# A change to a kernel

A Trainium2 kernel in raw Bass. Each change is traced through the code before it is run; then its result is given, and at the end why.

## The inputs

From the reference program:

~~~python
kernel_name = 'mk_macaron_d2_jaxref_r4_a55e92'
~~~

The reference program's inputs, by name, type and shape:

~~~text
L0_attn_x: float32 [8, 1024, 256]
L0_attn_W_qkv: float32 [256, 768]
L0_attn_W_o: float32 [256, 256]
L0_ffn_W_r: float32 [256, 256]
L0_ffn_W_k: float32 [256, 256]
L0_ffn_W_v: float32 [256, 256]
L0_ffn_mu_r: float32 [256]
L0_ffn_mu_k: float32 [256]
L1_attn_Wq: float32 [256, 256]
L1_attn_Wk: float32 [256, 256]
L1_attn_Wv: float32 [256, 256]
L1_attn_Wo: float32 [256, 256]
L1_ffn_W: float32 [256, 256]
L1_ffn_Wp: float32 [64, 256]
L1_ffn_bp: float32 [64]
L1_ffn_sim: float32 [64, 4]
L1_ffn_temp: float32 [1]
L1_ffn_Wd0: float32 [1, 256]
L1_ffn_Wu0: float32 [256, 1]
L1_ffn_Wd1: float32 [2, 256]
L1_ffn_Wu1: float32 [256, 2]
L1_ffn_Wd2: float32 [4, 256]
L1_ffn_Wu2: float32 [256, 4]
L1_ffn_Wd3: float32 [8, 256]
L1_ffn_Wu3: float32 [256, 8]
~~~

## The kernel

This version passes the check below. Parts that the changes do not touch are left out, as marked.

~~~python
import math
from contextlib import ExitStack
import numpy as np
import concourse.bass as bass
from concourse import mybir
F32 = mybir.dt.float32
F32R = mybir.dt.float32r
I32 = mybir.dt.int32
BF16 = mybir.dt.bfloat16
ALU = mybir.AluOpType
ACT = mybir.ActivationFunctionType
AX = mybir.AxisListType.X
P = 128
B, T, D = 8, 1024, 256
NB = B
H, DK = 16, 16
# ... lines 17 to 19 left out
CH = 512
NC = T // CH
# ... lines 22 to 33 left out
TERMS = 4
MROW = TERMS * DK
SROWS = MROW + 2
# ... lines 37 to 39 left out
NSLOT = 5
# ... lines 41 to 47 left out
def macaron(nc, a, out):
    ctx = ExitStack()
    with ctx:
# ... lines 51 to 75 left out
        xnT = [sb(f"xnT{c}", [P, KT, PAD + CH])[:] for c in range(NC)]
        stq = [sb(f"stq{i}", [P, 2, T], F32R)[:] for i in range(NSLOT)]
        stk = [sb(f"stk{i}", [P, 2, T], F32R)[:] for i in range(NSLOT)]
        vsm = sb("vsm", [P, NT, VW + DK])
        pexp = sb("pexp", [P, NPX, 2, CH])
        ypv = sb("ypv", [P, NC, CH])
# ... lines 82 to 105 left out
        qT = ar(0, KT, CH)
# ... lines 107 to 109 left out
        khT = ar(16, KT, CH)
# ... lines 111 to 114 left out
        scm = ar(27, G, CH)
        xmA = ar(35, 2, KT, D)
        kact = xmA
        xmB = ar(39, 2, KT, D)
        th = xmB
        xns = ar(35, 4, D)
        vst = ar(39, 4, H, VP)
        projb = [ar(43.5, 4, PROJ), ar(24, 4, PROJ)]
        psq = [ar(44.5, 4, PROJ), ar(25, 4, PROJ)]
        dgT = [ar(44.5, 4, P), ar(25, 4, P)]
        ropet = ar(0, 4, T)
        ra = ar(16, 2, CH)
        rb = ar(20, 2, CH)
        rhi = ar(24, 2, CH)
        rlo = ar(28, 2, CH)
        xnsq = ar(16, 4, D)
        yG = [ar(0, 4, D), ar(4, 4, D)]
        xnsG = yG
        yT1 = [ar(16, KT, CH), ar(20, KT, CH)]
        xnTG = yT1
        xt = ar(27, NC, 4, D)
        raw = ar(0, 8, KT, D)
        rawp = ar(18, D)
        rawd = ar(19, D)
        rawu = ar(20, KT, 4, HP)
        rsim = ar(22, 16, NE)
        rbp = ar(23, P)
        kmean = ar(24, KT, H)
        ones = ar(25, P)
        bank = [ctx.enter_context(nc.psum_tensor(f"bank{i}", [P, 2 * CH], F32)) for i in range(4)]
        def ps(i, n=1):
            return bank[i // 2][:, (i % 2) * CH:(i % 2) * CH + n * CH]
        mm = nc.tensor.matmul
        w_in, w_mem, w_pool, w_norm = sem("w_in"), sem("w_mem"), sem("w_pool"), sem("w_norm")
        w_x = [sem("w_x0"), sem("w_x1")]
        w_tr, w_cp, w_dve, w_act, w_ps2 = sem("w_tr"), sem("w_cp"), sem("w_dve"), sem("w_act"), sem("w_ps2")
        rope_d = nc.inline_tensor(rope_table(), name="rope_table").ap()
        q_d = nc.dram_tensor("q_halves", (NB * 4 * P, T), F32).ap()
        k_d = nc.dram_tensor("k_halves", (NB * 4 * P, T), F32).ap()
        v_d = nc.dram_tensor("v_rows", (NB * T, VW), F32).ap()
        y_d = nc.dram_tensor("y_rows", (NB * T, D), F32).ap()
        x_d = nc.dram_tensor("x_rows", (NB * T, D), F32).ap()
        zero_d = nc.inline_tensor(np.zeros((2, 2 * T), np.float32), name="zero_rows").ap()
        NLOAD = 8 + 1 + 1 + 1 + NE * 5 + 2 + 1 + 3
        with nc.allow_non_contiguous_dma(reason="small weights, once"), nc.Block() as block:
            @block.sync
            def _(sp):
                n = 0
                def load(dst, src):
                    nonlocal n
                    sp.dma_start(dst, src).then_inc(w_in, 16)
                    n += 1
                sp.wait_ge(w_mem, 2)
                for i, w in enumerate((a["L0_ffn_W_r"], a["L0_ffn_W_k"], a["L0_ffn_W_v"], a["L1_attn_Wq"], a["L1_attn_Wk"],
                                       a["L1_attn_Wv"], a["L1_ffn_W"], a["L1_attn_Wo"])):
                    load(raw[:, i], w.rearrange("(k p) c -> p k c", p=P))
                load(wqkv[:], a["L0_attn_W_qkv"].rearrange("(k p) c -> p k c", p=P))
                load(wo0[:], a["L0_attn_W_o"].rearrange("(k p) c -> p k c", p=P))
                load(rawp[0:PROJ], a["L1_ffn_Wp"])
                r0 = 0
                for e, r in enumerate(RANKS):
                    load(rawd[r0:r0 + r], a[f"L1_ffn_Wd{e}"])
                    for j in range(4):
                        load(rawu[:, :, j, r0:r0 + r], a[f"L1_ffn_Wu{e}"].rearrange("(k p) r -> p k r", p=P))
                    r0 += r
                for m, w in enumerate((a["L0_ffn_mu_k"], a["L0_ffn_mu_r"])):
                    load(mu[:, m, 0, :], w.rearrange("(k p) -> p k", p=P))
                load(bpb[:], a["L1_ffn_bp"].partition_broadcast(P))
                load(rsim[0:PROJ, 0], a["L1_ffn_sim"])
                load(rsim[0:PROJ, 1, 0:1], a["L1_ffn_temp"].partition_broadcast(PROJ))
                load(rsim[0:PROJ, 2, 0:1], a["L1_ffn_bp"].rearrange("(p o) -> p o", o=1))
                assert n == NLOAD, n
                for c in range(NC):
                    sp.dma_start(x[:, 4 * c:4 * c + 4], a["L0_attn_x"][0].rearrange("(t p) c -> p t c", p=P)[:, 4 * c:4 * c + 4]).then_inc(w_x[c], 16)
            @block.gpsimd
            def _(pool):
                nc.gpsimd.memset(rawu[:], 0.0).then_inc(w_mem, 1)
                nc.gpsimd.memset(rawd[:], 0.0).then_inc(w_mem, 1)
                for t, v in ((ident, 0.0), (identb, 0.0), (maskneg, 0.0), (mask01, 1.0), (hmask, 1.0), (ones, 1.0)):
                    nc.gpsimd.memset(t[:], v).then_inc(w_pool, 1)
                nc.gpsimd.memset(xnT[0][:, :, 0:PAD], 0.0)
                nc.gpsimd.memset(zcol[:], 0.0)
                nc.gpsimd.memset(vsm[:, :, VW:VW + DK], 0.0)
                nc.gpsimd.memset(mhalf[:], -0.5)
                for e in range(NE):
                    nc.gpsimd.memset(first[:, e:e + 1], float(NE - e))
                pool.wait_ge(w_pool, 6)
                def select(t, op, fill, base, pattern, cm):
                    return nc.gpsimd.affine_select(out=t, in_=t, compare_op=op, fill=fill, base=base,
                                                   pattern=pattern, channel_multiplier=cm)
                select(ident[:], ALU.not_equal, 1.0, 0, [[-1, P]], 1).then_inc(w_pool, 1)
                select(identb[:], ALU.not_equal, 1.0, 0, [[-1, P]], 1).then_inc(w_pool, 1)
                select(maskneg[:], ALU.is_ge, MASKED, 0, [[-1, P]], 1).then_inc(w_pool, 1)
                select(mask01[:], ALU.is_ge, 0.0, 0, [[1, P]], -1).then_inc(w_pool, 1)
                select(hmask[:], ALU.is_ge, 0.0, 0, [[-DK, H // KT]], 1).then_inc(w_pool, 1)
                pool.wait_ge(w_pool, 11)
                select(hmask[:], ALU.is_ge, 0.0, DK - 1, [[DK, H // KT]], -1).then_inc(w_pool, 1)
                pool.wait_ge(w_dve, 4)
                nc.gpsimd.tensor_scalar(rsim[0:PROJ, 5], rsim[0:PROJ, 5], 1e-24, None, ALU.max).then_inc(w_norm, 1)
                pool.wait_ge(w_norm, 1)
                nc.gpsimd.tensor_tensor(rsim[0:PROJ, 5], rsim[0:PROJ, 5], mhalf[0:PROJ, 0:NE], ALU.pow).then_inc(w_norm, 1)
            @block.tensor
            def _(pe):
                pe.wait_ge(w_in, 16 * NLOAD)
                pe.wait_ge(w_pool, 7)
                for m in range(7):
                    for k in range(KT):
                        for o in range(KT):
                            src = raw[:, m, o, k * P:(k + 1) * P]
                            last = nc.tensor.transpose(ps(m)[:, k * D + o * P:k * D + (o + 1) * P], src, ident[:])
                    last.then_inc(w_tr, 1)
                for k in range(KT):
                    nc.tensor.transpose(ps(7)[:, k * PROJ:(k + 1) * PROJ], rawp[0:PROJ, k * P:(k + 1) * P],
                                        ident[0:PROJ, 0:PROJ])
                    nc.tensor.transpose(ps(7)[:, 128 + 16 * k:144 + 16 * k], rawd[0:16, k * P:(k + 1) * P],
                                        ident[0:16, 0:16])
                    last = nc.tensor.transpose(ps(7)[:, 160 + k * P:160 + (k + 1) * P],
                                               rawu[:, k].rearrange("p j r -> p (j r)"), ident[:])
                last.then_inc(w_tr, 1)
                pe.wait_ge(w_cp, 2)
                for k in range(KT):
                    for o in range(KT):
                        last = nc.tensor.transpose(ps(0)[:, k * D + o * P:k * D + (o + 1) * P], raw[:, 7, o, k * P:(k + 1) * P],
                                                   ident[:])
                last.then_inc(w_tr, 1)
                pe.wait_ge(w_dve, 3)
                pe.wait_ge(w_cp, 5)
                mm(ps(2)[0:PROJ, 0:NE], ones[0:PROJ, 0:PROJ], rsim[0:PROJ, 3], start=True, stop=True).then_inc(w_ps2, 1)
                pe.wait_ge(w_dve, 7)
                for k in range(KT):
                    mm(ps(3)[:, 8 * k:8 * k + NE], rawp[0:PROJ, k * P:(k + 1) * P], rsim[0:PROJ, 6], start=True, stop=True)
                mm(ps(4)[:, 0:NE], rbp[0:PROJ, :], rsim[0:PROJ, 6], start=True, stop=True).then_inc(w_ps2, 1)
            @block.scalar
            def _(act):
                act.wait_ge(w_dve, 2)
                nc.scalar.activation(rsim[0:PROJ, 4, 0:1], rsim[0:PROJ, 4, 1:2], ACT.Exp).then_inc(w_act, 1)
            @block.vector
            def _(dve):
                dve.wait_ge(w_in, 16 * NLOAD)
                nc.vector.tensor_scalar(mu[:, :, 1, :], mu[:, :, 0, :], -1.0, 1.0, ALU.mult, ALU.add).then_inc(w_dve, 1)
                nc.vector.tensor_scalar(rsim[0:PROJ, 4, 1:2], rsim[0:PROJ, 1, 0:1], math.log(1.0 / 0.01), None,
                                        ALU.min).then_inc(w_dve, 1)
                nc.vector.tensor_tensor(rsim[0:PROJ, 3], rsim[0:PROJ, 0], rsim[0:PROJ, 0], ALU.mult).then_inc(w_dve, 1)
                for m, w in enumerate((wr0, wk0, wv0, wq1, wk1, wv1, wf1)):
                    dve.wait_ge(w_tr, m + 1)
                    if m in (3, 4):
                        for k in range(KT):
                            last = nc.vector.tensor_copy(w[:, k].rearrange("p (o i h) -> p o i h", o=2, i=DK // 2),
                                                         ps(m)[:, k * D:(k + 1) * D].rearrange("p (h i o) -> p o i h", o=2, i=DK // 2))
                        last.then_inc(w_cp, 1)
                    else:
                        nc.vector.tensor_copy(w[:].rearrange("p k c -> p (k c)"), ps(m)).then_inc(w_cp, 1)
                dve.wait_ge(w_tr, 8)
                nc.vector.tensor_copy(wroute[:, :, 0:PROJ], ps(7)[:, 0:128].rearrange("p (k c) -> p k c", k=KT))
                nc.vector.tensor_copy(wroute[:, :, PROJ:PROJ + NR], ps(7)[:, 128:160].rearrange("p (k c) -> p k c", k=KT)[:, :, 0:NR])
                nc.vector.tensor_copy(wup[:], ps(7)[:, 160:160 + D])
                dve.wait_ge(w_tr, 9)
                nc.vector.tensor_copy(wo1[:].rearrange("p k c -> p (k c)"), ps(0))
                dve.wait_ge(w_ps2, 1)
                nc.vector.tensor_copy(rsim[0:PROJ, 5], ps(2)[0:PROJ, 0:NE]).then_inc(w_dve, 1)
                dve.wait_ge(w_act, 1)
                dve.wait_ge(w_norm, 2)
                nc.vector.scalar_tensor_tensor(out=rsim[0:PROJ, 7], in0=rsim[0:PROJ, 0], scalar=rsim[0:PROJ, 4, 0:1],
                                               in1=rsim[0:PROJ, 5], op0=ALU.mult, op1=ALU.mult).then_inc(w_dve, 1)
                dve.wait_ge(w_dve, 5)
                nc.vector.tensor_copy(rsim[0:PROJ, 6], rsim[0:PROJ, 7]).then_inc(w_dve, 1)
                dve.wait_ge(w_pool, 12)
                nc.vector.reduce_sum(pmask[:], hmask[:].rearrange("p (i a) -> p a i", a=2), AX)
                nc.vector.tensor_copy(bdmask[:], hmask[:].unsqueeze(2).broadcast_to([P, H // KT, DK]))
                nc.vector.tensor_scalar(rbp[0:PROJ, :], ones[0:PROJ, :], rsim[0:PROJ, 2, 0:1], None, ALU.mult).then_inc(w_dve, 1)
                dve.wait_ge(w_ps2, 2)
                nc.vector.tensor_copy(wroute[:, :, PROJ + NR:RW], ps(3)[:, 0:16].rearrange("p (k c) -> p k c", k=KT)[:, :, 0:NE])
                nc.vector.tensor_copy(bsb[:], ps(4)[:, 0:NE])
                wk = wqkv[:, :, D:2 * D].rearrange("p k (h d) -> p k h d", h=H)
                for k in range(KT):
                    nc.vector.reduce_sum(kmean[:, k], wk[:, k], AX).then_inc(w_dve, 1)
                dve.wait_ge(w_dve, 9)
# ... lines 292 to 297 stand in the diff
        chunk_names = ("mixk mixr mix kact ksq kvar newton qbd vs sel rab rr rhi rlo qkout vone vout xsave xin gin xout "
                       "y_out").split()
        plain_names = ("carry st lz f_full f_free0 f_free1 f_free2 stack0 stack1 stack2 stack3 stack4 mrow0 mrow1 v_in r_full r_used "
                       "mx_comb m_hl t_ps exp_done causal pv_done ypv_done y_rec rope_in").split()
        s = {n: sem(n) for n in plain_names}
        for n in stream_names:
            s[n] = [sem(f"{n}{q}") for q in range(2 * NC)]
        for n in chunk_names:
            s[n] = [sem(f"{n}{c}") for c in range(NC)]
        stack_in = [s[f"stack{i}"] for i in range(NSLOT)]
        max_in = [s["mrow0"], s["mrow1"]]
        f_free = [s[f"f_free{i}"] for i in range(3)]
        tunits = [(c, kb, hp) for c in range(NC) for kb in range(4 * (c + 1)) for hp in range(2)]
        NTU = len(tunits)
        sunits = [(h, qb, k0, min(P * (qb + 1), k0 + CH)) for h in range(G) for qb in range(NT)
                  for k0 in range(0, P * (qb + 1), CH)]
        NSU = len(sunits)
        NU = NTU * NG
        DIAG = [u for u, (c, kb, hp) in enumerate(tunits) if kb >= 4 * c]
        LEAD = 30
        FT = 120
        F_AT = [(FT * b + 4, FT * b + 26) for b in range(NB)]
        SX = 129
        S_END = SX + NU * NB + 8
        CORE_TICKS = {}
        for tick in range(S_END * 5 // 4 + 2):
            if (4 * tick) // 5 != (4 * (tick - 1)) // 5:
                CORE_TICKS[tick] = (4 * tick) // 5
        G_AT = [FT * (b + 3) for b in range(NB - 2)] + [1014, 1134]
        G_AT = [(at, at + 2) for at in G_AT]
        NTICK = G_AT[-1][1] + 30
        score_at = {}
        for n in range(NSU * NG * NB):
            score_at[SX - LEAD + n // 2, n % 2] = divmod(n, NSU)
        max_tr_at = {SX - LEAD + NSU // 2 * (g + 1) + 1: g for g in range(NG * NB)}
        y_tr_at = {}
        for g in range(NG * NB):
            y_tr_at[SX + NTU * g + 11] = (g, 0)
            y_tr_at[SX + NTU * (g + 1) + 3] = (g, 1)
        sums_at = {SX + NTU * g + (10, NTU + 2)[c]: (g, c) for g in range(NG * NB) for c in range(NC)}
        def width(c, kb):
            return CH - max(0, kb - 4 * c) * P
        def slot(g, hp):
            return (2 * g + hp) % NSLOT
        def loads(g, hp):
            return (2 * g + hp) // NSLOT + 1
        def tokens(dram, b, c):
            return dram[b * T + c * CH:b * T + (c + 1) * CH].rearrange("(t p) c -> p t c", p=P)
        x_all = a["L0_attn_x"].rearrange("b t c -> (b t) c")
        out_all = out.rearrange("b t c -> (b t) c")
        def idle(n):
            for _ in range(n):
                yield
        if True:
            with nc.Block() as block:
                ftab = {}
                rtab = {}
                def f_take(*key):
                    n = len(ftab)
                    ftab[key] = n
                    if n >= 3:
                        nc.tensor.wait_ge(f_free[n % 3], n // 3)
                    return ps(5 + n % 3)
                def f_bank(*key):
                    return ps(5 + ftab[key] % 3)
                def f_filled(eng, *key):
                    eng.wait_ge(s["f_full"], ftab[key] + 1)
                def f_freed(*key):
                    return f_free[ftab[key] % 3]
                def f_gone(eng, *key):
                    eng.wait_ge(f_free[ftab[key] % 3], ftab[key] // 3 + 1)
                def r_take(*key):
                    n = len(rtab)
                    rtab[key] = n
                    if n >= 2:
                        nc.tensor.wait_ge(s["r_used"], n - 1)
                    return ps(3 + n % 2)
                def r_bank(*key):
                    return ps(3 + rtab[key] % 2)
                def r_filled(eng, *key):
                    eng.wait_ge(s["r_full"], rtab[key] + 1)
                def xv(q):
                    return xnT[q][:, :, PAD:PAD + CH] if q < NC else xnTG[q - NC]
# ... lines 381 to 416 left out
                def ffn_pe(c, b, f):
                    yield from ln_pe(c, b, 2 * f, xns)
                    yield from idle(2)
                    def gate(h):
                        nc.tensor.wait_ge(s["mix"][c], 8 * b + 4 * f + 2)
                        bk = f_take(c, b, "k", f, h)
                        for m in range(KT):
                            for k in range(KT):
                                last = mm(bk[:, m * D:(m + 1) * D], wk0[:, k, m * P:(m + 1) * P], xmA[:, h, k], start=k == 0,
                                          stop=k == KT - 1)
                        last.then_inc(s["f_full"], 1)
                    def recept(p):
                        nc.tensor.wait_ge(s["mix"][c], 8 * b + 4 * f + 4)
                        bk = f_take(c, b, "r", f, p)
                        for i in range(2):
                            for k in range(KT):
                                last = mm(bk[:, i * D:(i + 1) * D], xmB[:, p, k, i * P:(i + 1) * P], wr0[:, k], start=k == 0,
                                          stop=k == KT - 1)
                        last.then_inc(s["f_full"], 1)
                    def project(p):
                        nc.tensor.wait_ge(s["kact"][c], 4 * b + 2 * f + p + 1)
                        bk = f_take(c, b, "o", f, p)
                        for i in range(2):
                            for k in range(KT):
                                last = mm(bk[:, i * D:(i + 1) * D], kact[:, p, k, i * P:(i + 1) * P], wv0[:, k], start=k == 0,
# ... lines 442 to 456 left out
                def lin_pe(c, b):
# ... lines 458 to 460 left out
                    for m in range(KT):
                        bk = f_take(c, b, "q", m)
                        for k in range(KT):
                            last = mm(bk, wqkv[:, k, m * P:(m + 1) * P], xn[:, k], start=k == 0, stop=k == KT - 1)
                        last.then_inc(s["f_full"], 1)
                        yield
                    for j in range(4):
                        bk = f_take(c, b, "kv", j)
                        for k in range(KT):
                            last = mm(bk, xn[:, k, j * P:(j + 1) * P], wqkv[:, k, D:3 * D], start=k == 0, stop=k == KT - 1)
# ... lines 471 to 480 left out
                    def scores(j, half):
# ... lines 482 to 485 left out
                        for k in range(KT):
                            for i in range(2):
                                rows = slice(HP * (2 * half + i), HP * (2 * half + i + 1))
                                last = mm(bks[i][:, k * D:(k + 1) * D], khT[rows, k, j * P:(j + 1) * P], qbd[rows, j % 2, k],
# ... lines 490 to 492 left out
                    def state(j):
# ... lines 494 to 496 left out
                        bk = f_take(c, b, "st", j)
                        for k in range(KT):
                            last = mm(bk[:, k * P:(k + 1) * P], kh[:, j, k * P:(k + 1) * P],
                                      vlin[:, j, 4 * k:4 * k + 4].rearrange("p q (s d) -> p q s d", d=DK)[:, :, 0:3:2], start=True, stop=True)
                        last.then_inc(s["f_full"], 1)
                    def outputs(j):
                        t = 4 * c + j
                        if t == 1:
                            f_gone(nc.tensor, 0, b, "st", 0)
                        elif t:
                            nc.tensor.wait_ge(s["st"], 6 * b + t - 1)
# ... lines 508 to 512 left out
                        if t:
                            for k in range(KT):
                                mm(bk[:, k * P:(k + 1) * P], ssb[:, (t - 1) % 2, k], qT[:, k, j * P:(j + 1) * P], start=k == 0,
                                   stop=False, skip_group_check=True)
                        vrow = vlin[:, j].rearrange("p q d -> p (q d)")
                        for k in range(KT):
                            for o in range(2):
                                for r in range(G):
                                    at = 3 * DK * (4 * k + r) + DK * o
                                    last = mm(bk[HP * r:HP * (r + 1), k * P:(k + 1) * P], vrow[:, at:at + HP],
# ... lines 523 to 525 left out
                    def project(p):
# ... lines 527 to 529 left out
                        for i in range(2):
                            for k in range(KT):
                                last = mm(bk[:, i * D:(i + 1) * D], yT[:, k, (2 * p + i) * P:(2 * p + i + 1) * P], wo0[:, k],
# ... lines 533 to 551 left out
                def exp_pe(q, b, n):
# ... lines 553 to 557 left out
                    for t in range(4):
                        for k in range(KT):
                            last = mm(bk[:, t * RS:t * RS + RW], xn[:, k, t * P:(t + 1) * P], wroute[:, k], start=k == 0,
                                      stop=k == KT - 1)
                    last.then_inc(s["f_full"], 1)
                    yield from idle(8)
                    nc.tensor.wait_ge(s["es"][q], 17 * b + 17)
                    bk = f_take(q, b, "dgT")
                    for t in range(4):
                        last = nc.tensor.transpose(bk[0:NR, t * P:(t + 1) * P], dg[:, e, t, 0:NR], ident[:])
                    last.then_inc(s["f_full"], 1)
                    yield
                    yield
                    f_gone(nc.tensor, q, b, "dgT")
                    for p in range(2):
                        bk = f_take(q, b, "up", p)
                        for i in range(2):
                            t = 2 * p + i
                            for k in range(KT):
                                mm(bk[:, i * D:(i + 1) * D], xn[:, k, t * P:(t + 1) * P], wf1[:, k], start=k == 0, stop=False)
                            last = mm(bk[:, i * D:(i + 1) * D], dgT[e][0:NR, t], wup[0:NR], start=False, stop=True)
                        last.then_inc(s["f_full"], 1)
                        yield
                    yield
                def qkv_pe(c, b):
                    xn = xv(c)
                    yield from ln_pe(c, b, 4, xnsq)
                    xT_ready(nc.tensor, c, b, 4)
                    def heads(w, qk, m):
                        bk = f_take(c, b, "qk", qk, m)
                        for k in range(KT):
                            last = mm(bk, w[:, k, m * P:(m + 1) * P], xn[:, k], start=k == 0, stop=k == KT - 1)
                        last.then_inc(s["f_full"], 1)
                    for m in range(KT):
                        heads(wq1, 0, m)
                        yield
                    for p in range(2):
                        bk = f_take(c, b, "v1", p)
                        for i in range(2):
                            for k in range(KT):
                                last = mm(bk[:, i * D:(i + 1) * D], xn[:, k, (2 * p + i) * P:(2 * p + i + 1) * P], wv1[:, k],
                                          start=k == 0, stop=k == KT - 1)
                        last.then_inc(s["f_full"], 1)
                        yield
                    for m in range(KT):
                        heads(wk1, 1, m)
                        yield
                    yield from idle(4)
                def front_pe(c, b):
                    yield from ffn_pe(c, b, 0)
                    yield from lin_pe(c, b)
                    yield from ffn_pe(c, b, 1)
                    yield from exp_pe(c, b, 3)
                    yield from qkv_pe(c, b)
                def tail_pe(q, b):
                    c = q - NC
                    yield from idle(4)
                    nc.tensor.wait_ge(s["gin"][c], 32 * b + 32)
                    for k in range(KT):
                        bk = f_take(q, b, "yT", k)
                        for t in range(4):
                            last = nc.tensor.transpose(bk[:, t * P:(t + 1) * P], yG[c][:, t, k * P:(k + 1) * P], ident[:])
                        last.then_inc(s["f_full"], 1)
                    yield
                    yield
                    for k in range(KT):
                        f_gone(nc.tensor, q, b, "yT", k)
                    for p in range(2):
                        bk = f_take(q, b, "so", p)
                        for i in range(2):
                            for k in range(KT):
                                last = mm(bk[:, i * D:(i + 1) * D], yT1[c][:, k, (2 * p + i) * P:(2 * p + i + 1) * P], wo1[:, k],
                                          start=k == 0, stop=k == KT - 1)
                        last.then_inc(s["f_full"], 1)
                        yield
                    yield
                    yield from exp_pe(q, b, 0)
                    yield
                def score(g, i):
                    h, qb, k0, k1 = sunits[i]
                    b_ = slot(g, h // 2)
# ... lines 639 to 645 stand in the diff
                    last.then_inc(s["r_full"], 1)
                def tscore(u):
                    g, i = divmod(u, NTU)
                    c, kb, hp = tunits[i]
                    if i == 0:
                        nc.tensor.wait_ge(max_in[g % 2], 64 * (g // 2 + 1))
                    if u >= 1:
                        nc.tensor.wait_ge(s["exp_done"], u)
# ... lines 654 to 661 stand in the diff
                    c, kb, _ = tunits[i]
                    yu = NC * g + c
                    n = width(c, kb)
                    if g % NG == 0 and kb % 4 == 0:
                        nc.tensor.wait_ge(s["v_in"], 32 * (g // NG) + 16 * (kb // 4 + 1))
                    nc.tensor.wait_ge(s["exp_done"], u + 1)
                    if i in DIAG:
                        nc.tensor.wait_ge(s["causal"], len(DIAG) * g + DIAG.index(i) + 1)
                    if kb == 0 and yu >= 1:
                        nc.tensor.wait_ge(s["ypv_done"], yu)
                    for j in range(G):
                        at = VP * (G * (g % NG) + j)
                        last = mm(ps(2)[HP * j:HP * (j + 1), CH - n:CH], vsm[:, kb, at:at + HP], pexp[:, (u - 1 + j // 2) % NPX, j % 2, 0:n],
                                  start=kb == 0, stop=kb == 4 * c + 3, tile_position=(0, HP * j))
                    last.then_inc(s["pv_done"], 1)
                def core_pe(t, part):
                    u = t - SX
                    if part == 0 and 0 <= u + 1 < NU * NB:
                        tscore(u + 1)
                    if part == 1 and u % 2 and 3 <= u < NU * NB + 2:
                        values(u - 2)
                    if (t, part) in score_at:
                        score(*score_at[t, part])
                    if part == 2 and t in y_tr_at:
                        g, c = y_tr_at[t]
                        nc.tensor.wait_ge(s["ypv_done"], NC * g + c + 1)
                        bk = r_take("y", g, c)
                        for k in range(4):
                            last = nc.tensor.transpose(bk[:, k * P:(k + 1) * P], ypv[:, c, k * P:(k + 1) * P], ident[:])
                        last.then_inc(s["r_full"], 1)
                    if part == 2 and t in max_tr_at:
                        g = max_tr_at[t]
                        nc.tensor.wait_ge(s["mx_comb"], g + 1)
                        bk = r_take("m", g)
                        nc.tensor.transpose(bk[0:G * NT, 0:P], mxa[:, g % 2], ident[:]).then_inc(s["r_full"], 1)
                @block.tensor
                def _(pe):
                    weave(core_pe, front_pe, tail_pe)
                def ln_dve(q, b, n, dst, ready):
                    xs = xq(q)
                    ready()
                    for t in range(4):
                        nc.vector.bn_stats(stats[:, q, t], xs[:, t]).then_inc(s["ln"][q], 1)
                    nc.vector.wait_ge(s["ln"][q], 8 * norms(q, b, n) + 4)
                    for t in range(4):
                        nc.vector.bn_aggr(mv[:, q, t], stats[:, q, t]).then_inc(s["ln"][q], 1)
                    yield
                    yield
                    nc.vector.wait_ge(s["ln"][q], 8 * norms(q, b, n) + 8)
                    nc.vector.wait_ge(s["rs"][q], 2 * norms(q, b, n) + 2)
                    for t in range(4):
                        nc.vector.tensor_scalar(dst[:, t], xs[:, t], mv[:, q, t, 0:1], rstd[:, q, t:t + 1], ALU.subtract,
                                                ALU.mult).then_inc(s["xn"][q], 1)
                    yield
                    yield
                    yield
                def updated(q, b, n):
                    nc.vector.wait_ge(s["xu"][q], 4 * b + n)
                def ffn_dve(c, b, f):
                    def ready():
                        if f:
                            for p in range(2):
                                f_gone(nc.vector, c, b, "lo", p)
                        elif b:
                            nc.vector.wait_ge(s["xin"][c], 16 * b)
                        else:
                            nc.vector.wait_ge(w_x[c], 16)
                    yield from ln_dve(c, b, 2 * f, xns, ready)
                    yield
                    for m, (xm, name) in enumerate(((xmA, "mixk"), (xmB, "mixr"))):
                        for k in range(KT):
                            nc.vector.wait_ge(s[name][c], 4 * b + 2 * f + k + 1)
                            nc.vector.scalar_tensor_tensor(out=xm[:, :, k], in0=xv(c)[:, k].rearrange("p (h t) -> p h t", h=2),
                                                           scalar=mu[:, m, 0, k:k + 1], in1=xm[:, :, k], op0=ALU.mult,
                                                           op1=ALU.add).then_inc(s["mix"][c], 1)
                        yield
                    yield from idle(4)
                    for p in range(2):
                        f_gone(nc.vector, c, b, "r", f, p)
                        f_filled(nc.vector, c, b, "o", f, p)
# ... lines 742 to 764 left out
                def lin_dve(c, b):
# ... lines 766 to 789 left out
                    def state(j):
# ... lines 791 to 793 left out
                        f_filled(nc.vector, c, b, "st", j)
                        if t >= 2:
                            nc.vector.wait_ge(s["st"], 6 * b + t - 1)
                        nc.vector.tensor_tensor(smask if t else ssb[:, 0],
                                                f_bank(c, b, "st", j)[:, 0:D].rearrange("p (k c) -> p k c", k=KT),
                                                bdmask[:].rearrange("p h d -> p (h d)").unsqueeze(1).broadcast_to([P, KT, P]),
                                                ALU.mult).then_inc(f_freed(c, b, "st", j), 1)
# ... lines 801 to 876 left out
                def qkv_dve(c, b):
# ... lines 878 to 881 left out
                    def rope(qk, m):
                        f_filled(nc.vector, c, b, "qk", qk, m)
                        src = f_bank(c, b, "qk", qk, m)
                        cs = slice(c * CH, (c + 1) * CH)
# ... lines 886 to 948 left out
                def core_dve(t, part):
                    if (t, part) in score_at:
                        g, i = score_at[t, part]
                        h, qb, k0, k1 = sunits[i]
                        dst = mxa[:, g % 2, NT * h + qb:NT * h + qb + 1] if k0 == 0 else mxb[:, g % 2, 4 * h + qb - 4:4 * h + qb - 3]
                        r_filled(nc.vector, "s", g, i)
                        nc.vector.reduce_max(dst, r_bank("s", g, i)[:, 0:k1 - k0], AX).then_inc(s["r_used"], 1)
# ... lines 956 to 973 left out
                def ffn_act(c, b, f):
                    yield from ln_act(c, b, 2 * f)
                    xT_ready(nc.scalar, c, b, 2 * f)
                    if c == 0:
# ... lines 978 to 980 left out
                        nc.scalar.copy(xnT[1][:, :, PAD - 1:PAD], xnT[0][:, :, PAD + CH - 1:PAD + CH]).then_inc(s["carry"], 1)
                    else:
                        nc.scalar.wait_ge(s["carry"], 2 * b + f + 1)
                    for k in range(KT):
                        nc.scalar.activation(xmA[:, :, k], xnT[c][:, k, PAD - 1:PAD - 1 + CH].rearrange("p (h t) -> p h t", h=2),
# ... lines 986 to 1123 left out
                def core_act(t, part):
                    u = t - SX
                    if part == 0 and 0 <= u < NU * NB:
                        g, i = divmod(u, NTU)
                        c, kb, hp = tunits[i]
                        n = width(c, kb)
# ... lines 1130 to 1132 left out
                        nc.scalar.activation(pexp[:, u % NPX, :, 0:n], ps(0, 2).rearrange("p (j c) -> p j c", j=2)[:, :, 0:n], ACT.Exp,
                                             scale=DK ** -0.5).then_inc(s["exp_done"], 1)
                    if part == 0 and t in sums_at:
# ... lines 1136 to 1139 left out
                        nc.scalar.copy(ypv[:, c], ps(2)).then_inc(s["ypv_done"], 1)
# ... lines 1141 to 1151 left out
                def ffn_pool(c, b, f):
# ... lines 1153 to 1158 left out
                    for k in range(KT):
                        nc.gpsimd.tensor_scalar(xmB[:, :, k], xnT[c][:, k, PAD - 1:PAD - 1 + CH].rearrange("p (h t) -> p h t", h=2),
# ... lines 1161 to 1163 left out
                def lin_pool(c, b):
# ... lines 1165 to 1192 left out
                    def state(j):
# ... lines 1194 to 1196 left out
                        f_gone(nc.gpsimd, c, b, "st", j)
                        if t >= 2:
                            nc.gpsimd.wait_ge(s["st"], 6 * b + t - 1)
                            f_filled(nc.gpsimd, (t - 1) // 4, b, "y", (t - 1) % 4)
                        else:
                            f_gone(nc.gpsimd, 0, b, "st", 0)
                        nc.gpsimd.tensor_tensor(ssb[:, t % 2], ssb[:, (t - 1) % 2], smask, ALU.add).then_inc(s["st"], 1)
# ... lines 1204 to 1270 left out
                def stack_load(g, hp):
                    b, h = g // NG, G * (g % NG) + 2 * hp
                    b_ = slot(g, hp)
                    nc.sync.dma_start(stq[b_][MROW:SROWS].bitcast(F32).rearrange("p h t -> p (h t)"), zero_d).then_inc(stack_in[b_], 16)
                    qr, kr = (batch_rows(d, b).rearrange("(x h) t -> x (h t)", h=H)[:, T * h:T * (h + 2)] for d in (q_d, k_d))
                    for st, r, src in ((stq[b_], 0, qr[0:2 * DK]), (stk[b_], 0, kr[0:2 * DK]), (stq[b_], 2, qr[0:2 * DK]),
                                       (stk[b_], 2, kr[DK:2 * DK]), (stk[b_], 3, kr[0:DK])):
                        nc.sync.dma_start(st[DK * r:DK * r + src.shape[0]].bitcast(F32).rearrange("p h t -> p (h t)"), src).then_inc(
                            stack_in[b_], 16)
                load_at = {}
                for n in range(2 * NG * NB):
                    at = SX - LEAD + n * NSU // 4 - 4
                    if n >= NSLOT:
                        at = max(at, SX + NTU * ((n - NSLOT) // 2 + 1))
                    load_at.setdefault(at, []).append(divmod(n, 2))
                def core_sp(t, part):
# ... lines 1287 to 1289 left out
                    if t - 1 in max_tr_at:
                        g = max_tr_at[t - 1]
                        sp.wait_ge(s["r_used"], rtab["m", g] + 1)
                        for hp in range(2):
                            for i, m in enumerate((mhi, mlo)):
                                sp.dma_start(stq[slot(g, hp)][MROW + i:MROW + i + 1].bitcast(F32).rearrange("o h t -> o (h t)"),
# ... lines 1296 to 1301 left out
                    for g, hp in load_at.get(t, ()):
# ... lines 1303 to 1306 left out
                        if n >= NSLOT:
                            old = (n - NSLOT) // 2
# ... lines 1309 to 1319 left out
                def front_sp(c, b):
# ... lines 1321 to 1339 left out
                    def halves(dram, qk):
                        cs = slice(c * CH, (c + 1) * CH)
# ... lines 1342 to 1390 left out
~~~

## The check

Each version is built for the chip and then run in the instruction-level simulator with its race detector on. The run must end, and the outputs must be finite and agree with the reference within bounds. A version can fail by a data race, a semaphore race, a deadlock, NaN or inf, wrong values, a read of memory that it has not written, or a refusal by the build. The simulator fills memory that was never written with NaN and refuses most reads of bytes that still belong to an earlier tile. The race detector takes semaphore waits and drains, with what follows from them, as order. Queue order serves between TensorE's matmuls and transposes, except in the row-tile case below; on another engine it does not order a compute instruction's write after an earlier compute instruction's read, whatever the distance. It also counts as data races, when nothing orders them, two engines on one PSUM bank and 32-partition quadrant, reads included; two matmuls from different row tiles of one tiling mode into one bank and quadrant; and two Pool instructions in which different Q7 cores both read or both write the same 16 partitions, the cores being counted from each operand's start partition. A wait on an engine's compute instruction covers its earlier compute instructions. Most reads of SBUF or PSUM bytes last written under another tensor's name are refused, padding included.

## Change 1, to the kernel above

~~~diff
--- before.py
+++ after.py
@@ -292,6 +292,9 @@
                 for k in range(KT):
                     nc.vector.scalar_tensor_tensor(out=wk[:, k], in0=kmean[:, k].unsqueeze(2).broadcast_to([P, H, DK]),
                                                    scalar=-1.0 / DK, in1=wk[:, k], op0=ALU.mult, op1=ALU.add)
+                for st in (*stq, *stk):
+                    nc.vector.memset(st[MROW:P].bitcast(F32), 0.0).then_inc(w_dve, 1)
+                dve.wait_ge(w_dve, 9 + 2 * NSLOT)
                 for st in stk:
                     nc.vector.memset(st[MROW:SROWS].bitcast(F32), 1.0)
         stream_names = "ln rs xn xu es ep ea".split()
@@ -639,7 +642,7 @@
                     nc.tensor.wait_ge(stack_in[b_], 16 * ND * loads(g, h // 2))
                     bk = r_take("s", g, i)
                     diag = k1 == P * (qb + 1)
-                    last = mm(bk[:, 0:k1 - k0], stq[b_][0:SROWS, h % 2, qb * P:(qb + 1) * P], stk[b_][0:SROWS, h % 2, k0:k1],
+                    last = mm(bk[:, 0:k1 - k0], stq[b_][:, h % 2, qb * P:(qb + 1) * P], stk[b_][:, h % 2, k0:k1],
                               start=True, stop=not diag)
                     if diag:
                         last = mm(bk[:, k1 - k0 - P:k1 - k0], identb[:], maskneg[:], start=False, stop=True)
@@ -654,8 +657,8 @@
                     n = width(c, kb)
                     b_ = slot(g, hp)
                     for j in range(2):
-                        last = mm(ps(j)[:, 0:n], stk[b_][0:SROWS, j, kb * P:(kb + 1) * P],
-                                  stq[b_][0:SROWS, j, (c + 1) * CH - n:(c + 1) * CH], start=True, stop=True)
+                        last = mm(ps(j)[:, 0:n], stk[b_][:, j, kb * P:(kb + 1) * P],
+                                  stq[b_][:, j, (c + 1) * CH - n:(c + 1) * CH], start=True, stop=True)
                     last.then_inc(s["t_ps"], 1)
                 def values(u):
                     g, i = divmod(u, NTU)
~~~

### Trace

1. Hunks in order.
 - Setup, vector: ten new `nc.vector.memset(st[MROW:P].bitcast(F32), 0.0)` over `stq` and `stk`, each incrementing `w_dve`, then a wait for `9 + 2 * NSLOT`. The old memset of 1.0 on `stk` rows `MROW:SROWS` follows.
 - `score`: both operands go from rows `0:SROWS` to all rows; the output bank from `r_take` is unchanged.
 - `tscore`: the same widening, with `ps(0)` and `ps(1)` as outputs.

2. Shapes. `MROW` = 4 * 16 = 64 and `SROWS` = 66. Each stack is `[P, 2, T]` in F32R, so the memset covers partitions 64 to 127, both halves and 1024 columns. The contraction goes from 66 to 128 rows, with equal counts on the two sides. Both operands start at partition 0. The outputs keep 128 partitions and at most 512 fp32 columns, which is one bank.

3. Does the count in the new wait hold? The vector queue's increments of `w_dve` are: `mu` 1, `rsim[...,4,1:2]` 2, `rsim[...,3]` 3, `rsim[...,5]` 4, `rsim[...,7]` 5, `rsim[...,6]` 6, `rbp` 7, and the two `kmean` sums 8 and 9. The first new memset (`stq[0]`) gives 10, the sixth (`stk[0]`) 15, the last (`stk[4]`) 19. The wait is for 9 + 10 = 19. It can be met, and only when all ten are complete.

4. Can the added increments disturb another waiter? Tensor waits for 3 and 7, pool for 4, scalar for 2, and vector itself for 5 and 9. The new increments come after the 9 wait in the same stream, and only vector increments this semaphore. No earlier threshold can be met early.

5. Could the 0.0 land after the 1.0 in `stk[64:66]`? The Trainium skill's VectorE page says that the pipeline drain is no visibility fence for a dependent operation on the same engine. Here `dve.wait_ge(w_dve, 9 + 2 * NSLOT)` stands between the writes and covers every zero memset. The surviving bytes are 1.0 in rows 64 and 65, and 0.0 in rows 66 to 127.

6. Neighbours on vector. The two `scalar_tensor_tensor` instructions before the memsets write `wk` inside `wqkv` and read `kmean`. Neither touches a stack. The printed transposes, loads and pool memsets of the setup block touch no stack either, so the new writes meet no concurrent access there. `stq` and `stk` come from their own `sb` calls rather than from `ar`, so the arena's aliases do not reach them by the printed lines.

7. Who orders the new writes before the second block's DMAs? `stack_load` writes `stq[b_][MROW:SROWS]` from `zero_d`, which overlaps the memset for the first time. Those DMAs are issued inside the later `with nc.Block() as block`, while the memsets are in the first one. Between these, the stream's last zero memsets have already been waited for by vector at 19, and vector must end the first block before the second starts. The 1.0 write has no increment of its own, but it touches only `stk` rows 64 and 65, which no printed DMA writes.

8. Are all 128 rows written at first read? For slot 0, `g` = 0, `hp` = 0: `stq` receives rows 0:32 and 32:64, while `stk` receives 0:32, 32:48 and 48:64. Rows 64:66 of `stq` hold zeros and later the `mhi` and `mlo` rows; those of `stk` hold ones. Rows 66:128 of both hold memset zeros. With `(2 * g + hp) % NSLOT`, the slots run 0, 1, 2, 3, 4, then 0 again at `g` = 2, `hp` = 1; the memset loop covers all five indices. The last pair also reuses one of these five.

9. Do the padding rows survive reloads? All printed DMAs into a stack end at row 66. On a middle reload rows 66:128 are untouched, so the rows need no new wait. Rows below 66 retain `stack_in`, `max_in` and the reload guards. Part of `core_sp` is left out, but the diff gives it no new bytes to protect.

10. Values. Each extra contraction row contributes 0.0 * 0.0, since both sides are zeroed. Zeroing just one side would have left the matmuls reading never-written bytes of the other; `(*stq, *stk)` covers both. The 64 product rows and the ones rows against the maximum rows add as before.

11. Operand rules. The memset is a 64-partition write from partition 64, through an F32 view of F32R bytes, the form the 1.0 memset also uses. It is in SBUF, at 4-byte alignment. A 66-row contraction already crossed into the third 32-row group; 128 rows fill the array from row tile 0. `values` writes `ps(2)`, a different bank from `ps(0)` and `ps(1)`, so bank pairings do not change. No allocation grows.

12. Weighing. No count, order or coverage fault was found. The riskiest new access is the read of rows 66:128 in `score` and `tscore`; it is closed by the ten memsets and the block boundary, with the 19 wait protecting the ones rows. The forecast is that the version passes.

Verdict before the run: it passes the check (chance of passing: 95 in 100).

### Result

The version passed the check.

## Why change 1 passed

A near version failed with a data race:

~~~text
RaceCondition: Serialization hazard (Pool instruction with Q7 core 4 writing SBUF partitions 64-79 then Pool instruction with Q7 core 0 writing SBUF partitions 64-79): the earlier instruction is Pool instruction #15 and engine Pool is only synchronized with Pool instructions through #4 when the current instruction issues; two Q7 cores both reading, or both writing, the same 16 SBUF partitions at the same time can corrupt data and hang the Pool engine (seen on trn2 hardware). Make the Pool engine wait for the earlier instruction's completion before it issues the current one.
Earlier instruction:
[cut]
~~~

From that version to this one:

~~~diff
--- before.py
+++ after.py
@@ -196,6 +196,4 @@
                 nc.gpsimd.memset(zcol[:], 0.0)
                 nc.gpsimd.memset(vsm[:, :, VW:VW + DK], 0.0)
-                for st in stq:
-                    nc.gpsimd.memset(st[MROW:P].bitcast(F32), 0.0)
                 nc.gpsimd.memset(mhalf[:], -0.5)
                 for e in range(NE):
@@ -295,7 +293,7 @@
                     nc.vector.scalar_tensor_tensor(out=wk[:, k], in0=kmean[:, k].unsqueeze(2).broadcast_to([P, H, DK]),
                                                    scalar=-1.0 / DK, in1=wk[:, k], op0=ALU.mult, op1=ALU.add)
-                for st in stk:
+                for st in (*stq, *stk):
                     nc.vector.memset(st[MROW:P].bitcast(F32), 0.0).then_inc(w_dve, 1)
-                dve.wait_ge(w_dve, 9 + NSLOT)
+                dve.wait_ge(w_dve, 9 + 2 * NSLOT)
                 for st in stk:
                     nc.vector.memset(st[MROW:SROWS].bitcast(F32), 1.0)
~~~

The easiest place to break is the zeroing of partitions 64 to 127, because it depends on which engine does it. Here `for st in (*stq, *stk):` issues all ten memsets on vector, and `dve.wait_ge(w_dve, 9 + 2 * NSLOT)` waits for 19 before the 1.0 write to `stk`. The printed setup Pool operands keep starting at partition 0.

The near version ran `nc.gpsimd.memset(st[MROW:P].bitcast(F32), 0.0)` for `stq` between full-height Pool memsets. Cores are counted from the operand's start. At start 64, core 0 writes 64-79; at start 0, core 4 writes them. The message reports exactly that pair, core 4 earlier and core 0 later, with Pool synchronized only through #4. Instruction #15 is likely one of the start-0 memsets ahead of the loop, such as `vsm`; the operand is cut. Different tensors do not help, since the deciding rule, stated by the message and the check, concerns partitions. The GPSIMD page adds that consecutive Pool instructions are no barrier between cores.

Rows 66 to 127 of both stacks must still be written, with products of zero, since the matmuls now read all 128 rows; the vector loop zeroes both.

On a chip. No chip run of this version is shown, and a pass in the simulator leaves that open.

The trace in hindsight. The forecast was right. Steps 3, 5, 8 and 10 decided it: the `w_dve` count reaches 19, the zero writes precede the ones, and both operands are written in rows 66:128. 

The trace never asked what the choice of engine protects; step 6 looked only for shared buffers, while the near failure needs none. Step 7 rested on a guess about the block boundary ("vector must end the first block before the second starts"); no printed line states what the end of a block waits for, and the simulator's pass settles that doubt for the checker only. Steps 6 and 9 rested partly on left-out lines, the arena's allocation and parts of `core_sp`; no conflict was reported there.

To carry over. When setup memsets on a partial partition range are added or moved between engines, check on Pool which core each operand's start partition assigns to each 16 partitions, against every neighbouring Pool instruction without a wait, even on other tensors. When a contraction is widened, check that the added rows of both operands are written first.
